# A change to a kernel

A Trainium2 kernel in raw Bass. Each change is traced through the code before it is run; then its result is given, and at the end why.

## The inputs

The reference program's inputs, by name, type and shape:

~~~text
x: float32 [64, 128, 256]
adj: int32 [64, 128, 128]
L0_gnn_Wq: float32 [256, 256]
L0_gnn_bq: float32 [256]
L0_gnn_Wk: float32 [256, 256]
L0_gnn_bk: float32 [256]
L0_gnn_Wv: float32 [256, 256]
L0_gnn_bv: float32 [256]
L0_gnn_Wo: float32 [256, 256]
L0_gnn_bo: float32 [256]
L0_gnn_gamma: float32 [256]
L0_gnn_beta: float32 [256]
L1_gnn_Wq: float32 [256, 256]
L1_gnn_bq: float32 [256]
L1_gnn_Wk: float32 [256, 256]
L1_gnn_bk: float32 [256]
L1_gnn_Wv: float32 [256, 256]
L1_gnn_bv: float32 [256]
L1_gnn_gamma: float32 [256]
L1_gnn_beta: float32 [256]
~~~

## The kernel

This version passes the check below. Parts that the changes do not touch are left out, as marked.

~~~python
from contextlib import ExitStack
import numpy as np
import concourse.bass as bass
from concourse import mybir
FP32 = mybir.dt.float32
F32R = mybir.dt.float32r
I32 = mybir.dt.int32
ALU = mybir.AluOpType
ACT = mybir.ActivationFunctionType
B, N, D, H = 64, 128, 256, 8
HD = D // H
G = 4
C = D // 128
T = 2 * N
PAIRS = B // 2
NUM_HOP = 4
ALPHA = 0.1
LN_EPS = 1e-05
SCALE = 1.0 / float(np.sqrt(HD))
MASKED = -1.0e30
BIG = 3.0e38
class Pair:
    def __init__(self, number):
        self.number = number
    def __add__(self, d):
        return Pair(self.number + d)
    def __sub__(self, d):
        return Pair(self.number - d)
    @property
    def parity(self):
        return self.number % 2
    @property
    def real(self):
        return 0 <= self.number < PAIRS
    @property
    def last_two(self):
        return PAIRS - 2 <= self.number < PAIRS
    def is_(self, number):
        return self.number == number
class Count:
    def __init__(self, sem, per):
        self.sem, self.per = sem, per
    def at(self, pair, j=None):
        j = self.per if j is None else j
        return max(0, self.per * pair.number + j)
class DmaCount:
    def __init__(self, sems):
        self.sems = sems
    def sem(self, pair):
        return self.sems[pair.parity]
    def at(self, pair):
        return 16 * max(0, pair.number // 2 + 1)
def two_layers(nc, x, x_t, adj, w, rows, cols, ident_d, out):
    ctx = ExitStack()
    with ctx:
        def sb(name, shape, dt=FP32):
            return ctx.enter_context(nc.sbuf_tensor(name, shape, dt))
        def bank(name, n=1):
            return ctx.enter_context(nc.psum_tensor(name, [128, 512 * n], FP32))
        def count(name, per=1):
            return Count(ctx.enter_context(nc.semaphore(name)), per)
        def sem(name):
            return ctx.enter_context(nc.semaphore(name))
        def over_bc(name):
            return [[[count(f"{name}{l}_{b}{c}") for c in range(C)] for b in range(2)] for l in range(2)]
        def over_j(name):
            return [count(f"{name}{j}") for j in range(NUM_HOP)]
        P0, P1 = Pair(0), Pair(1)
        Q, R = Pair(PAIRS - 2), Pair(PAIRS - 1)
        NW = 7
        w_raw = [sb(f"w_raw{i}", [128, C, D]) for i in range(4, NW)]
        w_hi = sb("w_hi", [128, NW, C, D], F32R)
        w_lo = sb("w_lo", [128, NW, C, D], F32R)
        NR, NC = 6, 7
        BO0, GA0, BE0, BV1, GA1, BE1 = range(NR)
        BQ0c, BK0c, BQ1c, BK1c, BV0c, BE0c, GA0c = range(NC)
        row = sb("row", [128, NR, D])
# ... lines 78 to 80 left out
        bo_row = sb("bo_row", [128, 1, D])
        r_row = sb("r_row", [128, 1, D])
        b1_col = sb("b1_col", [128, 2, C])
        ident = sb("ident", [128, 128])
        mhalf = sb("mhalf", [128, 2])
        xt_in = [sb(f"xt_in{i}", [128, C, T]) for i in range(2)]
        x_in = [sb(f"x_in{i}", [128, 2, D]) for i in range(2)]
        adj_in = [sb(f"adj_in{i}", [128, 2, N], I32) for i in range(2)]
        mask = [sb(f"mask{i}", [128, 2, N]) for i in range(2)]
        def raw(i):
            if i < 4:
                return pT1[1][:, i // 2, 4 * (i % 2):4 * (i % 2) + 4, :].rearrange("p (c o) n -> p c (o n)", c=C)
# ... lines 93 to 97 left out
        sm = [sb(f"sm{l}", [128, 2, H, N]) for l in range(2)]
        nmax = [sb(f"nmax{l}", [128, 2, H]) for l in range(2)]
        ex = [sb(f"ex{l}", [128, 2, H, N]) for l in range(2)]
        tot = [sb(f"tot{l}", [128, 2, H]) for l in range(2)]
        rec = [sb(f"rec{l}", [128, 2, H]) for l in range(2)]
        pr = [sb(f"pr{l}", [128, 2, H, N]) for l in range(2)]
        v0 = sb("v0", [128, 2, D])
        v1 = [sb("v1", [128, 2, D]), w_raw[1]]
        v = [[v0, v0], v1]
        z0s = [sb("z0s", [128, 2, D]), w_raw[0]]
        pT0 = sb("pT0", [128, 2, H, N])
        pT1 = [sb(f"pT1_{i}", [128, 2, H, N]) for i in range(2)]
        pT = [[pT0, pT0], pT1]
        bst = [sb(f"bst{l}", [128, 2, 6]) for l in range(2)]
        mv = [sb(f"mv{l}", [128, 2, 2]) for l in range(2)]
        ve = [sb(f"ve{l}", [128, 2]) for l in range(2)]
        rstd = [sb(f"rstd{l}", [128, 2]) for l in range(2)]
        oh = sb("oh", [128, 2 * C, N], F32R)
        ol = sb("ol", [128, 2 * C, N], F32R)
        xb = sb("xb", [128, 2, D])
        y0 = sb("y0", [128, 2, D])
        xn = [sb(f"xn{i}", [128, 2, D]) for i in range(2)]
        zf = [sb(f"zf{i}", [128, 2, D]) for i in range(4)]
# ... lines 121 to 127 stand in the diff
        ps_k = [F[2], F[1]]
        ps_v = [F[0], F[2]]
        ps_T = [[[F[3], F[3]], [F[2], F[1]]],
                [[F[0], F[3]], [F[1], F[3]]]]
        ps_av, ps_wo, ps_x1 = F[1], F[1], F[1]
# ... lines 133 to 135 left out
        qr = [count(f"q{l}_ready", 2) for l in range(2)]
        kr = [count(f"k{l}_ready", 2) for l in range(2)]
        vr = [count(f"v{l}_ready", 2) for l in range(2)]
        sr = [count(f"s{l}_ready") for l in range(2)]
# ... lines 140 to 143 left out
        hr = over_j("hopT_ready")
        zr = over_j("hop_ready")
        q_s = [count(f"q{l}_saved") for l in range(2)]
        exps = [[count(f"exp{l}_{b}_done", 4) for b in range(2)] for l in range(2)]
        oh_s = count("oh_saved")
        x1h_s = count("x1h_saved")
        hT_s = over_j("hopT_saved")
        k_s = [count(f"k{l}_saved") for l in range(2)]
        v_s = [count(f"v{l}_saved") for l in range(2)]
        mx = over_bc("masked")
        rec_s = [[count(f"rec{l}_{b}_done") for b in range(2)] for l in range(2)]
# ... lines 155 to 160 left out
        bn_s = [count(f"bn{l}_done") for l in range(2)]
        ag_s = [count(f"aggr{l}_done") for l in range(2)]
        ve_s = [count(f"var_eps{l}_done") for l in range(2)]
        xn_s = [count(f"xn{b}_done") for b in range(2)]
        on_s = [count(f"out{b}_normed") for b in range(2)]
        z_s = over_j("hop_saved")
        pT_s = over_bc("pT_saved")
        xb_s = count("xb_done")
        pr_s = [[count(f"probs{l}_{b}_done") for b in range(2)] for l in range(2)]
        rstd_s = [count(f"rstd{l}_done") for l in range(2)]
        z0_s = count("z0s_done")
        xg_s = count("xn_scaled")
        xr_s = count("residual_done")
        zf_s = count("zf_done")
        og_s = count("out_scaled")
        o_s = count("out_done")
        xt_s = DmaCount([sem("xt_even"), sem("xt_odd")])
        adj_s = DmaCount([sem("adj_even"), sem("adj_odd")])
        x_s = DmaCount([sem("x_even"), sem("x_odd")])
        st_s = DmaCount([sem("store_even"), sem("store_odd")])
        w_in = [sem(f"w_in{i}") for i in range(NW)]
        row_in = sem("rows_in")
        col_in = sem("columns_in")
        id_in = sem("ident_in")
        wh_s = sem("w_hi_done")
        wl_s = sem("w_lo_done")
        bq_s = sem("bq0s_done")
        sc_s = sem("spread_col_done")
        mh_s = sem("mhalf_done")
        fold_r = sem("folds_ready")
        rr_s = sem("r_row_begun")
# ... lines 192 to 197 stand in the diff
            return W_ORDER.index(i) + 1
        def run(step, begin, end):
            for t in range(begin, end):
                step(Pair(t))
        def both(r):
            return r.broadcast_to([128, 2, D])
# ... lines 204 to 206 left out
        def _(sp):
            def load_xt(p):
                if p.real:
                    sp.wait_ge(xl_s.sem, xl_s.at(p - 2))
                    sp.dma_start(xt_in[p.parity][:, :, :], x_t[bass.ds(p.number, 1)].rearrange("a p c t -> (a p) c t")
                                 ).then_inc(xt_s.sem(p), 16)
            def load_adj(p):
                if p.real:
                    sp.wait_ge(mask_s.sem, mask_s.at(p - 2))
                    sp.dma_start(adj_in[p.parity][:, :, :], adj[bass.ds(p.number * 2, 2)].rearrange("b n m -> n b m")
                                 ).then_inc(adj_s.sem(p), 16)
            def load_x(p):
                if p.real:
                    sp.wait_ge(xb_s.sem, xb_s.at(p - 2))
                    sp.dma_start(x_in[p.parity][:, :, :], x[bass.ds(p.number * 2, 2)].rearrange("b n d -> n b d")
                                 ).then_inc(x_s.sem(p), 16)
            def load_w(i):
                sp.dma_start(raw(i), w[i].rearrange("(c p) o -> p c o", p=128)).then_inc(w_in[i], 16)
            def store(p):
# ... lines 226 to 235 stand in the diff
            load_w(W_ORDER[1])
            sp.dma_start(col[:, :, :], cols).then_inc(col_in, 16)
            load_adj(P0)
            load_w(W_ORDER[2])
            sp.dma_start(ident[:, :], ident_d).then_inc(id_in, 16)
# ... lines 241 to 244 left out
            sp.dma_start(row[:, :, :], rows.partition_broadcast(128)).then_inc(row_in, 16)
            load_w(4)
            load_w(5)
            load_w(6)
            def step(t):
                load_xt(t + 2)
                store(t - 9)
                load_x(t + 1)
                load_adj(t + 2)
            run(step, 0, PAIRS + 9)
            for p in (Q, R):
                sp.wait_ge(st_s.sem(p), st_s.at(p) + 16)
        @block.tensor
        def _(pe):
            parts = ((0, 0), (0, 1), (1, 0))
            def free(*after):
                for saved, p in after:
                    if p.real:
                        pe.wait_ge(saved.sem, saved.at(p))
                        return
            def weight(p, i):
                if p.is_(0):
                    pe.wait_ge(wh_s, turn(i))
                    pe.wait_ge(wl_s, turn(i))
            def project_T(l, i, c, dst, done):
                x_p, w_p = (xh[l], xl[l]), (w_hi, w_lo)
                for n, (a, e) in enumerate(parts):
                    for kc in range(C):
                        last = nc.tensor.matmul(dst[:, c * T:(c + 1) * T], w_p[e][:, i, kc, c * 128:(c + 1) * 128],
                                                x_p[a][:, kc, :], start=(n == 0 and kc == 0),
                                                stop=(n == 2 and kc == C - 1))
                last.then_inc(done.sem, 1)
            def project(x_p, b, i, dst, done):
                w_p = (w_hi, w_lo)
                for n, (a, e) in enumerate(parts):
                    for kc in range(C):
                        last = nc.tensor.matmul(dst[:, b * D:(b + 1) * D], x_p[a](kc), w_p[e][:, i, kc, :],
                                                start=(n == 0 and kc == 0), stop=(n == 2 and kc == C - 1))
                last.then_inc(done.sem, 1)
# ... lines 284 to 306 left out
            def scores(l, p):
                if p.real:
                    pe.wait_ge(q_s[l].sem, q_s[l].at(p))
                    pe.wait_ge(k_s[l].sem, k_s[l].at(p))
                    for b in range(2):
                        for c in range(C):
                            for g in range(G):
                                r = slice(32 * g, 32 * g + 32)
                                o = 512 * g + (b * C + c) * N
                                last = nc.tensor.matmul(psS[:, o:o + N], qT[l][r, c, b * N:(b + 1) * N],
                                                        kT[l][r, c, b * N:(b + 1) * N], start=True, stop=True)
                    last.then_inc(sr[l].sem, 1)
            def turn_probs(l, b, c, p):
                if p.real:
# ... lines 321 to 323 left out
                    for g in range(G):
                        last = nc.tensor.transpose(ps_T[l][b][c][:, g * N:(g + 1) * N], pr[l][:, b, G * c + g, :],
                                                   ident[:, :])
                    last.then_inc(tr[l][b][c].sem, 1)
            def spread(p_T, dst, src, done):
                for b in range(2):
                    for c in range(C):
                        for g in range(G):
                            h = G * c + g
                            o = b * D + c * N
                            last = nc.tensor.matmul(dst[32 * g:32 * g + 32, o:o + N], src[:, b, h * HD:(h + 1) * HD],
                                                    p_T[:, b, h, :], start=True, stop=True)
                last.then_inc(done.sem, 1)
            def attend(p):
                if p.real:
                    pe.wait_ge(v_s[0].sem, v_s[0].at(p))
                    for saved in pT_s[0][0] + pT_s[0][1]:
                        pe.wait_ge(saved.sem, saved.at(p))
# ... lines 342 to 348 left out
            def turn_x1(p):
                if p.real:
                    for b in range(2):
                        pe.wait_ge(xn_s[b].sem, xn_s[b].at(p))
                    for kc in range(C):
                        for b in range(2):
                            o = kc * T + b * N
                            last = nc.tensor.transpose(ps_x1[:, o:o + N], xn[p.parity][:, b, kc * 128:(kc + 1) * 128],
                                                       ident[:, :])
                    last.then_inc(x1r.sem, 1)
            def hop(j, p):
                if p.real:
                    if j:
                        pe.wait_ge(z_s[j - 1].sem, z_s[j - 1].at(p))
                    else:
                        pe.wait_ge(v_s[1].sem, v_s[1].at(p))
                        for saved in pT_s[1][0] + pT_s[1][1]:
                            pe.wait_ge(saved.sem, saved.at(p))
                    spread(pT1[p.parity], ps_h[j], z[p.parity] if j else v1[p.parity], hr[j])
            def turn_hop(j, p):
                if p.real:
                    pe.wait_ge(hT_s[j].sem, hT_s[j].at(p))
                    for b in range(2):
                        for c in range(C):
# ... lines 373 to 378 stand in the diff
                    pe.wait_ge(w_in[i], 16)
                    for kc in range(C):
                        last = nc.tensor.matmul((ps_fold_bo, ps_fold)[n][:, :D], spread_col[:, n, kc, :],
                                                raw(i)[:, kc, :], start=(kc == 0), stop=(kc == C - 1))
                    last.then_inc(fold_r, 1)
                for n, i in ((0, 4), (1, 5)):
                    pe.wait_ge(w_in[i], 16)
                    for c in range(C):
                        o = D + n * C + c
                        for kc in range(C):
                            last = nc.tensor.matmul(ps_fold[:, o:o + 1], raw(i)[:, kc, c * 128:(c + 1) * 128],
                                                    col[:, BE0c, kc:kc + 1], start=(kc == 0), stop=(kc == C - 1))
                last.then_inc(fold_r, 1)
            def begin():
# ... lines 393 to 401 left out
                free((v_s[0], Pair(0)))
# ... lines 403 to 646 left out
            def end():
# ... lines 648 to 814 left out
                hop(1, Pair(29))
# ... lines 816 to 819 left out
                free((hT_s[1], Pair(29)))
                turn_hop(3, Pair(28))
                free((hT_s[3], Pair(28)))
                values(1, 0, Pair(31))
                free((z_s[2], Pair(28)))
                turn_hop(1, Pair(29))
                free((z_s[3], Pair(28)))
                turn_probs(1, 0, 1, Pair(30))
                values(1, 1, Pair(31))
                free((z_s[1], Pair(29)))
# ... lines 830 to 832 left out
                free((v_s[1], Pair(31)))
                hop(2, Pair(29))
                free((pT_s[1][0][0], Pair(30)))
                hop(0, Pair(30))
                free((hT_s[2], Pair(29)))
                turn_hop(0, Pair(30))
                free((hT_s[0], Pair(30)))
                turn_hop(2, Pair(29))
                free((pT_s[1][1][1], Pair(30)))
                hop(1, Pair(30))
                free((z_s[0], Pair(30)))
                hop(3, Pair(29))
                free((z_s[2], Pair(29)))
                turn_hop(1, Pair(30))
                free((hT_s[1], Pair(30)))
                turn_probs(1, 0, 1, Pair(31))
                free((z_s[1], Pair(30)))
                turn_probs(1, 0, 0, Pair(31))
                free((pT_s[1][1][0], Pair(30)))
                turn_probs(1, 1, 0, Pair(31))
                free((pT_s[1][0][1], Pair(31)))
                turn_probs(1, 1, 1, Pair(31))
                free((hT_s[3], Pair(29)))
# ... lines 856 to 883 stand in the diff
        @block.scalar
        def _(act):
            def round_w(i):
                act.wait_ge(w_in[i], 16)
                if i < 4:
                    nc.scalar.activation(w_hi[:, i, :, :], raw(i), ACT.Copy).then_inc(wh_s, 1)
                else:
                    for kc in range(C):
                        last = nc.scalar.activation(w_hi[:, i, kc, :], raw(i)[:, kc, :], ACT.Copy,
                                                    scale=col[:, GA0c, kc:kc + 1])
                    last.then_inc(wh_s, 1)
            def save_v(l, p):
                if p.real:
                    act.wait_ge(vr[l].sem, vr[l].at(p))
                    if l:
                        act.wait_ge(hr[0].sem, hr[0].at(p - 2))
                        act.wait_ge(z0_s.sem, z0_s.at(p - 2))
                    else:
                        act.wait_ge(avr.sem, avr.at(p - 1))
                    nc.scalar.activation(v[l][p.parity][:, :, :], ps_v[l][:, :].rearrange("p (b d) -> p b d", b=2), ACT.Copy
                                         ).then_inc(v_s[l].sem, 1)
            def split_hi(p):
                if p.real:
                    act.wait_ge(xt_s.sem(p), xt_s.at(p))
                    act.wait_ge(vr[0].sem, vr[0].at(p - 1))
                    nc.scalar.activation(xh[0][:, :, :], xt_in[p.parity][:, :, :], ACT.Copy).then_inc(xh_s.sem, 1)
# ... lines 910 to 919 left out
            def save_pT(l, b, c, p):
                if p.real:
                    act.wait_ge(tr[l][b][c].sem, tr[l][b][c].at(p))
                    if l:
                        act.wait_ge(hr[NUM_HOP - 1].sem, hr[NUM_HOP - 1].at(p - 2))
# ... lines 925 to 941 left out
            def save_hop(j, p):
                if p.real:
                    act.wait_ge(hr[j].sem, hr[j].at(p))
                    if j == 0:
                        act.wait_ge(zr[NUM_HOP - 1].sem, zr[NUM_HOP - 1].at(p - 2))
                    nc.scalar.activation(hT[p.parity][:, :, :], ps_h[j][:, :].rearrange("p (a n) -> p a n", n=N),
                                         ACT.Copy, scale=1.0 - ALPHA).then_inc(hT_s[j].sem, 1)
# ... lines 949 to 1107 left out
            def end():
# ... lines 1109 to 1181 left out
                save_hop(1, Pair(28))
                save_hop(3, Pair(27))
# ... lines 1184 to 1193 left out
                save_hop(2, Pair(28))
# ... lines 1195 to 1198 left out
                save_hop(1, Pair(29))
                save_hop(3, Pair(28))
# ... lines 1201 to 1209 left out
                save_hop(2, Pair(29))
# ... lines 1211 to 1213 left out
                exp_two(1, 1, 0, 0, Pair(31))
                save_hop(1, Pair(30))
                save_hop(3, Pair(29))
                save_pT(1, 0, 1, Pair(31))
                save_pT(1, 0, 0, Pair(31))
# ... lines 1219 to 1228 stand in the diff
        @block.vector
        def _(dve):
            def split_w(i):
                dve.wait_ge(wh_s, turn(i))
                if i < 4:
                    nc.vector.tensor_tensor(w_lo[:, i, :, :], raw(i), w_hi[:, i, :, :].bitcast(FP32),
                                            ALU.subtract).then_inc(wl_s, 1)
                else:
                    for kc in range(C):
                        last = nc.vector.scalar_tensor_tensor(
                            out=w_lo[:, i, kc, :], in0=raw(i)[:, kc, :], scalar=col[:, GA0c, kc:kc + 1],
                            in1=w_hi[:, i, kc, :].bitcast(FP32), op0=ALU.mult, op1=ALU.subtract)
                    last.then_inc(wl_s, 1)
            def split_hi(p):
                if p.real:
                    dve.wait_ge(xt_s.sem(p), xt_s.at(p))
                    dve.wait_ge(vr[0].sem, vr[0].at(p - 1))
                    nc.vector.tensor_copy(xh[0][:, :, :], xt_in[p.parity][:, :, :]).then_inc(xh_s.sem, 1)
            def split_lo(p):
                if p.real:
                    dve.wait_ge(xh_s.sem, xh_s.at(p))
                    nc.vector.tensor_tensor(xl[0][:, :, :], xt_in[p.parity][:, :, :], xh[0][:, :, :].bitcast(FP32),
                                            ALU.subtract).then_inc(xl_s.sem, 1)
            def make_mask(p, last=(1, 0)):
                if p.real:
                    dve.wait_ge(adj_s.sem(p), adj_s.at(p))
                    read = mx[1][last[0]][last[1]]
                    dve.wait_ge(read.sem, read.at(p - 2))
                    nc.vector.tensor_scalar(mask[p.parity][:, :, :], adj_in[p.parity][:, :, :], 0.0, MASKED,
                                            ALU.is_equal, ALU.mult).then_inc(mask_s.sem, 1)
            def save_q(l, p):
                if p.real:
                    if p.is_(0):
# ... lines 1262 to 1265 left out
                    if l:
                        last = nc.vector.tensor_tensor(qT[l][:, :, :], raw, along(b1_col[:, 0, :]), ALU.add)
                    else:
                        last = nc.vector.scalar_tensor_tensor(out=qT[l][:, :, :], in0=raw, scalar=SCALE,
                                                              in1=along(bq0s[:, :]), op0=ALU.mult, op1=ALU.add)
                    last.then_inc(q_s[l].sem, 1)
# ... lines 1272 to 1280 left out
            def mask_scores(l, b, c, p):
                if p.real:
# ... lines 1283 to 1285 left out
                    for g in range(G):
                        h, o = G * c + g, 512 * g + (b * C + c) * N
                        last = nc.vector.tensor_tensor_reduce(
                            sm[l][:, b, h, :], psS[:, o:o + N], mask[p.parity][:, b, :], -1.0, BIG,
                            ALU.add, ALU.min, nmax[l][:, b, h:h + 1])
                    last.then_inc(mx[l][b][c].sem, 1)
# ... lines 1292 to 1296 left out
            def save_hop(j, p):
                if p.real:
                    dve.wait_ge(hr[j].sem, hr[j].at(p))
                    if j == 0:
                        dve.wait_ge(zr[NUM_HOP - 1].sem, zr[NUM_HOP - 1].at(p - 2))
                    nc.vector.tensor_scalar(hT[p.parity][:, :, :], ps_h[j][:, :].rearrange("p (a n) -> p a n", n=N),
                                            1.0 - ALPHA, None, ALU.mult).then_inc(hT_s[j].sem, 1)
# ... lines 1304 to 1315 left out
            def save_y(p):
                if p.real:
                    dve.wait_ge(wor.sem, wor.at(p))
                    dve.wait_ge(xb_s.sem, xb_s.at(p))
                    for used in xn_s:
                        dve.wait_ge(used.sem, used.at(p - 1))
                    nc.vector.tensor_tensor(y0[:, :, :], ps_wo[:, :].rearrange("p (b d) -> p b d", b=2), xb[:, :, :],
                                            ALU.add).then_inc(y_s.sem, 1)
            def statistics(l, p):
                if p.real:
                    if l:
                        dve.wait_ge(z_s[NUM_HOP - 1].sem, z_s[NUM_HOP - 1].at(p))
                    else:
                        dve.wait_ge(y_s.sem, y_s.at(p))
                    y = y1[p.parity] if l else y0
                    for b in range(2):
                        last = nc.vector.bn_stats(bst[l][:, b, :], y[:, b, :])
                    last.then_inc(bn_s[l].sem, 1)
            def aggregate(l, p):
                if p.real:
                    dve.wait_ge(bn_s[l].sem, bn_s[l].at(p))
                    for b in range(2):
                        if l and (p - 1).last_two:
                            dve.wait_ge(end_s[b], 1)
                        else:
                            used = (on_s if l else xn_s)[b]
                            dve.wait_ge(used.sem, used.at(p - 1))
                    for b in range(2):
                        last = nc.vector.bn_aggr(mv[l][:, b, :], bst[l][:, b, :])
                    last.then_inc(ag_s[l].sem, 1)
            def add_eps(l, p):
                if p.real:
                    dve.wait_ge(ag_s[l].sem, ag_s[l].at(p))
                    dve.wait_ge(rstd_s[l].sem, rstd_s[l].at(p - 1))
                    nc.vector.tensor_scalar(ve[l][:, :], mv[l][:, :, 1], LN_EPS, None, ALU.add).then_inc(ve_s[l].sem, 1)
            def normalise(l, b, p):
# ... lines 1352 to 1359 stand in the diff
                        y, dst, done = y0, xn[p.parity], xn_s[b]
                    nc.vector.tensor_scalar(dst[:, b, :], y[:, b, :], mv[l][:, b, 0:1], rstd[l][:, b:b + 1],
                                            ALU.subtract, ALU.mult).then_inc(done.sem, 1)
# ... lines 1363 to 1375 stand in the diff
                if p.real:
                    dve.wait_ge(zr[j].sem, zr[j].at(p))
                    if j == NUM_HOP - 1:
                        dve.wait_ge(zf_s.sem, zf_s.at(p))
                        for used in on_s:
                            dve.wait_ge(used.sem, used.at(p - 2))
                        dst, add = y1[p.parity], zf[p.number % 4]
                    else:
                        if j == 0:
                            dve.wait_ge(z0_s.sem, z0_s.at(p))
                            dve.wait_ge(hr[NUM_HOP - 1].sem, hr[NUM_HOP - 1].at(p - 2))
# ... lines 1387 to 1392 stand in the diff
                    dve.wait_ge(row_in, 16)
                    nc.vector.tensor_tensor(bo_row[:, 0, :], ps_fold_bo[:, :D], row[:, BO0, :], ALU.add
                                            ).then_inc(fold_s, 1)
                elif n == 1:
                    nc.vector.tensor_tensor(r_row[:, 0, :], ps_fold[:, :D], row[:, BE0, :], ALU.add
                                            ).then_inc(rr_s, 1)
                    dve.wait_ge(rr_s, 1)
                    nc.vector.tensor_tensor(r_row[:, 0, :], r_row[:, 0, :], row[:, BV1, :], ALU.add).then_inc(fold_s, 1)
                else:
                    nc.vector.tensor_tensor(b1_col[:, :, :], ps_fold[:, D:D + 2 * C].rearrange("p (w c) -> p w c", w=2),
                                            col[:, BQ1c:BK1c + 1, :], ALU.add).then_inc(fold_s, 1)
# ... lines 1404 to 1407 left out
            nc.vector.tensor_scalar(bq0s[:, :], col[:, BQ0c, :], SCALE, None, ALU.mult).then_inc(bq_s, 1)
# ... lines 1409 to 1596 left out
            def end():
# ... lines 1598 to 1647 left out
                add_hop(3, Pair(27))
                save_y(Pair(31))
                statistics(0, Pair(31))
                aggregate(0, Pair(31))
                add_eps(0, Pair(31))
                add_hop(1, Pair(28))
                statistics(1, Pair(27))
                normalise(0, 0, Pair(31))
                normalise(1, 0, Pair(26))
                normalise(0, 1, Pair(31))
                normalise(1, 1, Pair(26))
                aggregate(1, Pair(27))
                save_hop(0, Pair(29))
                add_eps(1, Pair(27))
                save_x1l(Pair(31))
                add_hop(0, Pair(29))
                add_hop(2, Pair(28))
                normalise(1, 0, Pair(27))
                reciprocals(1, 0, Pair(30))
                reciprocals(1, 1, Pair(30))
                normalise(1, 1, Pair(27))
# ... lines 1669 to 1671 left out
                add_hop(3, Pair(28))
                add_hop(1, Pair(29))
# ... lines 1674 to 1676 left out
                statistics(1, Pair(28))
                aggregate(1, Pair(28))
                save_hop(0, Pair(30))
                reciprocals(1, 0, Pair(31))
                add_eps(1, Pair(28))
                add_hop(0, Pair(30))
                add_hop(2, Pair(29))
                reciprocals(1, 1, Pair(31))
                add_hop(1, Pair(30))
# ... lines 1686 to 1717 stand in the diff
        @block.gpsimd
        def _(pool):
            nc.gpsimd.memset(mhalf[:, :], -0.5).then_inc(mh_s, 1)
            pool.wait_ge(mh_s, 1)
            def probabilities(l, b, p):
                if p.real:
# ... lines 1724 to 1726 left out
                    nc.gpsimd.tensor_tensor(pr[l][:, b, :, :], ex[l][:, b, :, :],
                                            rec[l][:, b, :].unsqueeze(2).broadcast_to([128, H, N]), ALU.mult
                                            ).then_inc(pr_s[l][b].sem, 1)
            def inverse_root(l, p):
                if p.real:
                    pool.wait_ge(ve_s[l].sem, ve_s[l].at(p))
                    for b in range(2):
                        if l and (p - 1).last_two:
                            pool.wait_ge(end_s[b], 1)
                        else:
                            used = (on_s if l else xn_s)[b]
                            pool.wait_ge(used.sem, used.at(p - 1))
                    nc.gpsimd.tensor_tensor(rstd[l][:, :], ve[l][:, :], mhalf[:, :], ALU.pow).then_inc(rstd_s[l].sem, 1)
            def add_bias(p):
                if p.real:
                    if p.is_(0):
# ... lines 1743 to 1745 left out
                    nc.gpsimd.tensor_tensor(xb[:, :, :], x_in[p.parity][:, :, :], both(bo_row[:, :, :]), ALU.add
                                            ).then_inc(xb_s.sem, 1)
            def scale_residual(p):
                if p.real:
                    if p.is_(0):
# ... lines 1751 to 1753 left out
                    pool.wait_ge(z_s[NUM_HOP - 1].sem, z_s[NUM_HOP - 1].at(p - 4))
                    nc.gpsimd.tensor_tensor(zf[p.number % 4][:, :, :], xn[p.parity][:, :, :], both(row[:, GA0:GA0 + 1, :]),
                                            ALU.mult).then_inc(xg_s.sem, 1)
            def shift_residual(p):
                if p.real:
                    if p.is_(0):
                        pool.wait_ge(fold_s, 2)
                    pool.wait_ge(xg_s.sem, xg_s.at(p))
                    nc.gpsimd.tensor_tensor(zf[p.number % 4][:, :, :], zf[p.number % 4][:, :, :], both(r_row[:, :, :]), ALU.add
                                            ).then_inc(xr_s.sem, 1)
            def restart_term(p):
                if p.real:
                    pool.wait_ge(v_s[1].sem, v_s[1].at(p))
                    pool.wait_ge(z_s[NUM_HOP - 2].sem, z_s[NUM_HOP - 2].at(p - 2))
                    pool.wait_ge(zf_s.sem, zf_s.at(p - 2))
                    nc.gpsimd.tensor_scalar(z0s[p.parity][:, :, :], v1[p.parity][:, :, :], ALPHA, 0.0, ALU.mult, ALU.add
                                            ).then_inc(z0_s.sem, 1)
            def last_term(p):
                if p.real:
                    pool.wait_ge(z0_s.sem, z0_s.at(p))
                    pool.wait_ge(xr_s.sem, xr_s.at(p))
                    nc.gpsimd.tensor_tensor(zf[p.number % 4][:, :, :], z0s[p.parity][:, :, :], zf[p.number % 4][:, :, :], ALU.add
                                            ).then_inc(zf_s.sem, 1)
            def scale_out(p):
# ... lines 1778 to 1790 stand in the diff
                probabilities(0, 1, Pair(0))
                add_bias(Pair(1))
                inverse_root(0, Pair(0))
                scale_residual(Pair(0))
                probabilities(0, 1, Pair(1))
                probabilities(0, 0, Pair(1))
                inverse_root(0, Pair(1))
# ... lines 1798 to 1809 left out
                inverse_root(0, Pair(2))
# ... lines 1811 to 1820 left out
                inverse_root(0, Pair(3))
# ... lines 1822 to 1828 left out
                inverse_root(0, Pair(4))
# ... lines 1830 to 1851 left out
            def end():
                inverse_root(1, Pair(24))
                restart_term(Pair(28))
                scale_out(Pair(24))
                shift_out(Pair(23))
                inverse_root(1, Pair(25))
                probabilities(0, 0, Pair(31))
                inverse_root(0, Pair(30))
# ... lines 1860 to 1863 left out
                inverse_root(1, Pair(26))
                scale_out(Pair(25))
# ... lines 1866 to 1869 left out
                shift_out(Pair(24))
                inverse_root(0, Pair(31))
                scale_residual(Pair(31))
                shift_out(Pair(25))
                inverse_root(1, Pair(27))
# ... lines 1875 to 1877 left out
                scale_out(Pair(26))
# ... lines 1879 to 1881 left out
                scale_out(Pair(27))
# ... lines 1883 to 1885 left out
                inverse_root(1, Pair(28))
                shift_out(Pair(26))
                scale_out(Pair(28))
                last_term(Pair(30))
                last_term(Pair(31))
                shift_out(Pair(27))
                shift_out(Pair(28))
# ... lines 1893 to 1904 stand in the diff
def kernel(**inputs):
    from concourse import bacc
    from concourse.bass_utils import run_bass_kernel_spmd
    def arr(name):
        return np.ascontiguousarray(inputs[name])
# ... lines 1910 to 1924 left out
    out = nc.dram_tensor("out", (B, N, D), FP32, kind="ExternalOutput").ap()
# ... lines 1926 to 1928 left out
~~~

## The check

Each version is built for the chip and then run in the instruction-level simulator with its race detector on. The run must end, and the outputs must be finite and agree with the reference within bounds. A version can fail by a data race, a semaphore race, a deadlock, NaN or inf, wrong values, a read of memory that it has not written, or a refusal by the build. The simulator fills memory that was never written with NaN and refuses most reads of bytes that still belong to an earlier tile.

## Change 1, to the kernel above

~~~diff
--- before.py
+++ after.py
@@ -121,7 +121,7 @@
         hT = [sb(f"hT{i}", [128, 2 * C, N]) for i in range(2)]
         z = [sb(f"z{i}", [128, 2, D]) for i in range(2)]
         y1 = [sb(f"y1_{i}", [128, 2, D]) for i in range(2)]
-        o_t = [sb(f"o_t{i}", [128, 2, D]) for i in range(2)]
+        o_t = [sb(f"o_t{i}", [128, 2, D]) for i in range(4)]
         psS = bank("psS", 4)
         F = [bank(f"psF{i}") for i in range(4)]
         ps_q = [F[0], F[3]]
@@ -192,6 +192,12 @@
         fold_s = sem("folds_saved")
         scaled_s = [sem(f"last_scaled{b}") for b in range(2)]
         end_s = [sem(f"last_out{b}") for b in range(2)]
+        hop_r = [sem(f"last_hop{b}_ready") for b in range(2)]
+        hop_s = [sem(f"last_hop{b}_saved") for b in range(2)]
+        bn_b = [sem(f"last_bn{b}_done") for b in range(2)]
+        ag_b = [sem(f"last_aggr{b}_done") for b in range(2)]
+        ve_b = [sem(f"last_var_eps{b}_done") for b in range(2)]
+        rstd_b = [sem(f"last_rstd{b}_done") for b in range(2)]
         block = ctx.enter_context(nc.Block())
         W_ORDER = (0, 1, 2, 3, 4, 5, 6)
         def turn(i):
@@ -226,10 +232,10 @@
                 if p.last_two:
                     for b in range(2):
                         sp.wait_ge(end_s[b], p.number - Q.number + 1)
-                        sp.dma_start(out[p.number * 2 + b], o_t[p.parity][:, b, :]).then_inc(st_s.sem(p), 16)
+                        sp.dma_start(out[p.number * 2 + b], o_t[p.number % 4][:, b, :]).then_inc(st_s.sem(p), 16)
                 elif p.real:
                     sp.wait_ge(o_s.sem, o_s.at(p))
-                    sp.dma_start(out[bass.ds(p.number * 2, 2)].rearrange("b n d -> n b d"), o_t[p.parity][:, :, :]
+                    sp.dma_start(out[bass.ds(p.number * 2, 2)].rearrange("b n d -> n b d"), o_t[p.number % 4][:, :, :]
                                  ).then_inc(st_s.sem(p), 16)
             load_xt(P0)
             load_w(W_ORDER[0])
@@ -373,6 +379,19 @@
                             o = b * D + c * 128
                             last = nc.tensor.transpose(ps_u[j][:, o:o + 128], hT[p.parity][:, b * C + c, :], ident[:, :])
                     last.then_inc(zr[j].sem, 1)
+            def last_hop(j, b):
+                if j:
+                    pe.wait_ge(hop_s[b], j)
+                else:
+                    pe.wait_ge(v_s[1].sem, v_s[1].at(R))
+                    for saved in pT_s[1][b]:
+                        pe.wait_ge(saved.sem, saved.at(R))
+                src = z[R.parity] if j else v1[R.parity]
+                for h in range(H):
+                    o = 512 * b + h * HD
+                    last = nc.tensor.matmul(psS[:, o:o + HD], pT1[R.parity][:, b, h, :], src[:, b, h * HD:(h + 1) * HD],
+                                            start=True, stop=True)
+                last.then_inc(hop_r[b], 1)
             def folds():
                 pe.wait_ge(sc_s, 1)
                 for n, i in ((0, 3), (1, 6)):
@@ -856,28 +875,20 @@
                 hop(2, Pair(30))
                 free((pT_s[1][1][1], Pair(31)))
                 turn_hop(3, Pair(29))
-                free((pT_s[1][0][0], Pair(31)))
-                hop(0, Pair(31))
+                last_hop(0, 0)
+                last_hop(0, 1)
                 free((hT_s[2], Pair(30)))
-                turn_hop(0, Pair(31))
-                free((hT_s[0], Pair(31)))
                 turn_hop(2, Pair(30))
+                last_hop(1, 0)
+                last_hop(1, 1)
                 free((z_s[3], Pair(29)))
-                hop(1, Pair(31))
-                free((z_s[0], Pair(31)))
                 hop(3, Pair(30))
-                free((z_s[2], Pair(30)))
-                turn_hop(1, Pair(31))
-                free((hT_s[1], Pair(31)))
+                last_hop(2, 0)
+                last_hop(2, 1)
+                free((hT_s[3], Pair(30)))
                 turn_hop(3, Pair(30))
-                free((hT_s[3], Pair(30)))
-                hop(2, Pair(31))
-                free((z_s[1], Pair(31)))
-                turn_hop(2, Pair(31))
-                free((hT_s[2], Pair(31)))
-                hop(3, Pair(31))
-                free((z_s[3], Pair(30)))
-                turn_hop(3, Pair(31))
+                last_hop(3, 0)
+                last_hop(3, 1)
             begin()
             run(step, 7, PAIRS)
             end()
@@ -1219,10 +1230,7 @@
                 save_pT(1, 1, 1, Pair(31))
                 save_pT(1, 1, 0, Pair(31))
                 save_hop(2, Pair(30))
-                save_hop(1, Pair(31))
                 save_hop(3, Pair(30))
-                save_hop(2, Pair(31))
-                save_hop(3, Pair(31))
             begin()
             run(step, 7, PAIRS)
             end()
@@ -1352,8 +1360,8 @@
                 if p.real and not (l and p.last_two):
                     dve.wait_ge(rstd_s[l].sem, rstd_s[l].at(p))
                     if l:
-                        dve.wait_ge(st_s.sem(p), st_s.at(p - 2))
-                        y, dst, done = y1[p.parity], o_t[p.parity], on_s[b]
+                        dve.wait_ge(st_s.sem(p), st_s.at(p - 4))
+                        y, dst, done = y1[p.parity], o_t[p.number % 4], on_s[b]
                     else:
                         dve.wait_ge(x1r.sem, x1r.at(p - 2))
                         dve.wait_ge(xg_s.sem, xg_s.at(p - 2))
@@ -1363,13 +1371,14 @@
             def finish(b, p):
                 if p.last_two:
                     n = p.number - Q.number + 1
-                    dve.wait_ge(rstd_s[1].sem, rstd_s[1].at(p))
-                    dve.wait_ge(st_s.sem(p), st_s.at(p - 2))
-                    nc.vector.scalar_tensor_tensor(out=o_t[p.parity][:, b, :], in0=y1[p.parity][:, b, :],
+                    dve.wait_ge(*((ag_b[b], 1) if p.is_(R.number) else (ag_s[1].sem, ag_s[1].at(p))))
+                    dve.wait_ge(st_s.sem(p), st_s.at(p - 4))
+                    nc.vector.scalar_tensor_tensor(out=o_t[p.number % 4][:, b, :], in0=y1[p.parity][:, b, :],
                                                    scalar=mv[1][:, b, 0:1], in1=row[:, GA1, :],
                                                    op0=ALU.subtract, op1=ALU.mult).then_inc(scaled_s[b], 1)
                     dve.wait_ge(scaled_s[b], n)
-                    nc.vector.scalar_tensor_tensor(out=o_t[p.parity][:, b, :], in0=o_t[p.parity][:, b, :],
+                    dve.wait_ge(*((rstd_b[b], 1) if p.is_(R.number) else (rstd_s[1].sem, rstd_s[1].at(p))))
+                    nc.vector.scalar_tensor_tensor(out=o_t[p.number % 4][:, b, :], in0=o_t[p.number % 4][:, b, :],
                                                    scalar=rstd[1][:, b:b + 1], in1=row[:, BE1, :],
                                                    op0=ALU.mult, op1=ALU.add).then_inc(end_s[b], 1)
             def add_hop(j, p):
@@ -1387,6 +1396,32 @@
                         dst, add = z[p.parity], z0s[p.parity]
                     nc.vector.tensor_tensor(dst[:, :, :], ps_u[j][:, :].rearrange("p (b d) -> p b d", b=2), add[:, :, :],
                                             ALU.add).then_inc(z_s[j].sem, 1)
+            def take_hop(j, b):
+                dve.wait_ge(hop_r[b], j + 1)
+                src = psS[:, 512 * b:512 * b + D]
+                if j < NUM_HOP - 1:
+                    if j == 0:
+                        dve.wait_ge(z0_s.sem, z0_s.at(R))
+                        dve.wait_ge(hr[NUM_HOP - 1].sem, hr[NUM_HOP - 1].at(R - 2))
+                    dst, add = z[R.parity], z0s[R.parity]
+                else:
+                    dve.wait_ge(zf_s.sem, zf_s.at(R))
+                    for used in on_s:
+                        dve.wait_ge(used.sem, used.at(R - 2))
+                    dst, add = y1[R.parity], zf[R.number % 4]
+                nc.vector.scalar_tensor_tensor(out=dst[:, b, :], in0=src, scalar=1.0 - ALPHA, in1=add[:, b, :],
+                                               op0=ALU.mult, op1=ALU.add).then_inc(hop_s[b], 1)
+            def last_statistics(b):
+                dve.wait_ge(hop_s[b], NUM_HOP)
+                nc.vector.bn_stats(bst[1][:, b, :], y1[R.parity][:, b, :]).then_inc(bn_b[b], 1)
+            def last_aggregate(b):
+                dve.wait_ge(bn_b[b], 1)
+                dve.wait_ge(end_s[b], 1)
+                nc.vector.bn_aggr(mv[1][:, b, :], bst[1][:, b, :]).then_inc(ag_b[b], 1)
+            def last_eps(b):
+                dve.wait_ge(ag_b[b], 1)
+                dve.wait_ge(rstd_s[1].sem, rstd_s[1].at(Q))
+                nc.vector.tensor_scalar(ve[1][:, b:b + 1], mv[1][:, b, 1:2], LN_EPS, None, ALU.add).then_inc(ve_b[b], 1)
             def save_fold(n):
                 dve.wait_ge(fold_r, 3 if n else 1)
                 if n == 0:
@@ -1686,32 +1721,34 @@
                 normalise(1, 0, Pair(28))
                 normalise(1, 1, Pair(28))
                 add_hop(3, Pair(29))
-                save_hop(0, Pair(31))
+                take_hop(0, 0)
+                take_hop(0, 1)
                 statistics(1, Pair(29))
                 aggregate(1, Pair(29))
-                add_hop(0, Pair(31))
                 add_hop(2, Pair(30))
                 add_eps(1, Pair(29))
-                add_hop(1, Pair(31))
-                add_hop(3, Pair(30))
+                take_hop(1, 0)
+                take_hop(1, 1)
                 normalise(1, 1, Pair(29))
                 normalise(1, 0, Pair(29))
+                take_hop(2, 0)
+                take_hop(2, 1)
+                add_hop(3, Pair(30))
                 statistics(1, Pair(30))
                 aggregate(1, Pair(30))
-                add_hop(2, Pair(31))
                 add_eps(1, Pair(30))
-                normalise(1, 0, Pair(30))
                 finish(0, Pair(30))
-                normalise(1, 1, Pair(30))
                 finish(1, Pair(30))
-                add_hop(3, Pair(31))
-                statistics(1, Pair(31))
-                aggregate(1, Pair(31))
-                add_eps(1, Pair(31))
-                normalise(1, 1, Pair(31))
+                take_hop(3, 0)
+                last_statistics(0)
+                take_hop(3, 1)
+                last_aggregate(0)
+                last_statistics(1)
+                last_eps(0)
+                last_aggregate(1)
+                last_eps(1)
+                finish(0, Pair(31))
                 finish(1, Pair(31))
-                normalise(1, 0, Pair(31))
-                finish(0, Pair(31))
             begin()
             run(step, 7, PAIRS)
             end()
@@ -1778,13 +1815,18 @@
                 if p.real and not p.last_two:
                     for b in range(2):
                         pool.wait_ge(on_s[b].sem, on_s[b].at(p))
-                    nc.gpsimd.tensor_tensor(o_t[p.parity][:, :, :], o_t[p.parity][:, :, :], both(row[:, GA1:GA1 + 1, :]),
+                    nc.gpsimd.tensor_tensor(o_t[p.number % 4][:, :, :], o_t[p.number % 4][:, :, :], both(row[:, GA1:GA1 + 1, :]),
                                             ALU.mult).then_inc(og_s.sem, 1)
             def shift_out(p):
                 if p.real and not p.last_two:
                     pool.wait_ge(og_s.sem, og_s.at(p))
-                    nc.gpsimd.tensor_tensor(o_t[p.parity][:, :, :], o_t[p.parity][:, :, :], both(row[:, BE1:BE1 + 1, :]),
+                    nc.gpsimd.tensor_tensor(o_t[p.number % 4][:, :, :], o_t[p.number % 4][:, :, :], both(row[:, BE1:BE1 + 1, :]),
                                             ALU.add).then_inc(o_s.sem, 1)
+            def last_root(b):
+                pool.wait_ge(ve_b[b], 1)
+                pool.wait_ge(end_s[b], 1)
+                nc.gpsimd.tensor_tensor(rstd[1][:, b:b + 1], ve[1][:, b:b + 1], mhalf[:, b:b + 1], ALU.pow
+                                        ).then_inc(rstd_b[b], 1)
             def begin():
                 add_bias(Pair(0))
                 probabilities(0, 0, Pair(0))
@@ -1893,12 +1935,9 @@
                 inverse_root(1, Pair(29))
                 scale_out(Pair(29))
                 inverse_root(1, Pair(30))
-                scale_out(Pair(30))
                 shift_out(Pair(29))
-                inverse_root(1, Pair(31))
-                scale_out(Pair(31))
-                shift_out(Pair(30))
-                shift_out(Pair(31))
+                last_root(0)
+                last_root(1)
             begin()
             run(step, 7, PAIRS)
             end()
~~~

### Trace

1. Hunks in order.
   - `o_t` goes from 2 to 4 buffers of [128, 2, D].
   - Six semaphore pairs are added: `hop_r`, `hop_s`, `bn_b`, `ag_b`, `ve_b`, `rstd_b`.
   - `store` reads `o_t[p.number % 4]`; `st_s` is unchanged.
   - PE `last_hop(j, b)` is new: it writes `psS` columns 512b to 512b+255.
   - The PE tail drops hop and turn_hop of pair 31 with their `free` lines.
   - The ACT tail drops three `save_hop` of pair 31.
   - `normalise` and `finish` index `o_t` by 4 and wait `st_s.at(p - 4)`; `finish` uses `ag_b`, `rstd_b`.
   - `take_hop`, `last_statistics`, `last_aggregate`, `last_eps` are added on DVE and its tail is reordered.
   - Pool gets the 4-deep index and `last_root`; its tail is trimmed.

2. Space and operands. Two more buffers of 2·256·4 = 2048 bytes add 4 KiB per partition. The printed large tensors, with omitted ones estimated, come to about 190 KiB, clear of the roughly 208 KiB usable. `take_hop` has one PSUM input and one SBUF input; `last_root` works on SBUF only. All are legal.

3. Value of `last_hop`. The old `spread` gave (src.T @ pT) as [32, N] and transposed it later. The new matmul takes `pT1[...][:, b, h, :]` as stationary and `src[:, b, h*HD:(h+1)*HD]` as moving, giving [n, 32] = Σ_m pT[m, n]·src[m, d] at o = 512b + 32h. h = 7 ends at 512b + 256, inside a bank. Each matmul is one complete group, so `start=True` clearing the bank's bits loses no data. `take_hop` computes 0.9·psum + z0s, or + zf for j = 3. The arithmetic matches.

4. Does `last_hop(0, 0)` hit bank 0 while DVE still reads scores there? Bank 0 holds g = 0 scores for both b. Earlier on PE, `turn_probs(1, 1, 0, Pair(31))` and `turn_probs(1, 1, 1, Pair(31))` are issued, but their opening waits are omitted. The printed `free((pT_s[1][1][1], Pair(31)))` covers one b = 1 half, and `save_pT` waits for the transposes. Probabilities for b = 1 are written whole per b, from exponents of masked scores. That chain puts the b = 1 mask reads first; the b = 0 waits stand in `last_hop` itself. No collision appears.

5. Reuse of `psS` and `z[1]` across hops. `last_hop(1, 0)` waits `hop_s[0] >= 1`, which `take_hop(0, 0)` raises after reading bank 0 and writing z. `take_hop(1, 0)` waits `hop_r[0] >= 2`, so `last_hop(1, 0)` has finished reading z. The last trip, j = 3, waits 3 and 4 in the same way. Pair 29's readers of `z[1]` are closed by `hr[3].at(29)`.

6. Removed PE frees. `ps_T[1][0][0]` is F[0]; its `free` before `hop(0, 31)` is gone, but `last_hop(0, 0)` waits both `pT_s[1][0]`. `last_hop(0, 1)` waits `pT_s[1][1]`, which covers F[1] and F[3]. `ps_h` and `ps_u` are omitted; the remaining frees `hT_s[2]` of 30 and `z_s[3]` of 29 still precede `hop(3, 30)` and `turn_hop(3, 30)`. No printed conflict results.

7. Tail statistics. `bst[1][:, 0]` is overwritten after `finish(0, 30)` waited `ag_s[1].at(30)`, so pair 30's aggregate is over. `mv[1][:, b]` is overwritten after `end_s[b] >= 1`, which also follows rstd 30 and hence `add_eps`. `ve` waits `rstd_s[1].at(30)`. `rstd[1][:, b]` is written by `last_root` after `end_s[b] >= 1`, and `finish(b, 31)` waits `rstd_b[b]`. Each new name has its writer before its reader.

8. Could the tail wait in a circle? PE `last_hop(1)` needs `take_hop(0)`, placed before DVE's pair 30 work. `hop(3, 30)` needs `add_hop(2, 30)`, placed before `take_hop(1)`. `take_hop(2)` needs `last_hop(2)`, which precedes `turn_hop(3, 30)` on PE. Pool reaches `inverse_root(1, 30)` after `scale_out(29)`, needing `normalise` 29, which sits earlier on DVE. `finish(0, 31)` needs `last_root(0)`, which needs `last_eps(0)`, placed before it. `z_s` at 31 is no longer raised, and no printed wait asks for it. No cycle.

9. Store semaphores. `st_s` still has two, chosen by `p.parity`, and `at(p) = 16 * max(0, p.number // 2 + 1)`. For p = 0 to 3, `at(p - 4)` is 0: right for fresh buffers. For p = 4 it is `at(0)` = 16 on `store_even`. For p = 29 it is `at(25)` = 16·13 = 208 on `store_odd`; pair 25 is the 13th odd store (1, 3, ..., 25). The totals are right.

10. Which stores can be in flight at that wait? Before, `normalise(1, b, p)` waited `at(p - 2)`, so store p, following it through `on_s`, `og_s` and `o_s`, could start only once store p − 2 had landed: one transfer in flight per semaphore. Now store 27 follows only `st_s.at(23)`. Store 25 and store 27 may therefore both be open, both raising `store_odd`.

11. Is store 27 held back until the wait for 25 is over? On Pool, `shift_out(Pair(27))` comes before `inverse_root(1, Pair(29))`, and `normalise` of 29 waits `rstd_s` of 29 before waiting `st_s >= 208`. So `o_s` can already admit store 27, and SP may have issued it. Does SP order the two? `store` waits only `o_s`, and the printed loads wait `xl_s`, `mask_s` and `xb_s`. The only printed waits on `st_s` are in `normalise`, `finish` and the closing SP loop. Pair 28 waits the other semaphore. Nothing forces store 25 complete before store 27 starts.

12. Consequence. The Trainium skill's DMA page states that completion is not FIFO per issuing engine, and that two DMAs in flight on one semaphore can let a wait pass early because the later one's engine increments fill the count. Here increments of store 27 can lift `store_odd` to 208 while store 25 still reads `o_t[1]`; `normalise(1, 1, 29)` then overwrites it. At p = 31, `finish` waits 224 for store 27 with store 29 possibly open. The closing SP waits ask for the total (272), so they are sound.

13. Weighing. The new hop chain, its PSUM reuse and the split statistics all close. The 4-deep `o_t` over two parity semaphores does not: a wait for store p − 4 can be met by increments of store p − 2, perhaps from the steady loop on. An overwrite of `o_t` is the data-side result of that same ambiguity, and the ambiguous wait comes first. The forecast is a report of a semaphore race on `store_even` or `store_odd`.

Verdict before the run: it fails with a semaphore race (chance of passing: 10 in 100).

### Result

The version failed with a semaphore race.

~~~text
SemaphoreRace: DVE (I-18411) waits for semaphore $203 store_odd >= 176, which can be met by SP (I-295) (incremented it to 176) and also by SP (I-301) (incremented it to 192): on hardware the wait may pass after either.
~~~

## Trying a fix

Steps 11 and 12 found this fault. The DVE's `store_odd >= 176` is `at(21)`, the wait of pair 25; SP's I-295 and I-301 are stores 21 and 23, raising it to 176 and 192. Each of the four `o_t` buffers needs its own store semaphore.

~~~diff
--- before.py
+++ after.py
@@ -48,7 +48,7 @@
         self.sems = sems
     def sem(self, pair):
-        return self.sems[pair.parity]
+        return self.sems[pair.number % len(self.sems)]
     def at(self, pair):
-        return 16 * max(0, pair.number // 2 + 1)
+        return 16 * max(0, pair.number // len(self.sems) + 1)
 def two_layers(nc, x, x_t, adj, w, rows, cols, ident_d, out):
     ctx = ExitStack()
@@ -178,5 +178,5 @@
         adj_s = DmaCount([sem("adj_even"), sem("adj_odd")])
         x_s = DmaCount([sem("x_even"), sem("x_odd")])
-        st_s = DmaCount([sem("store_even"), sem("store_odd")])
+        st_s = DmaCount([sem(f"store{i}") for i in range(4)])
         w_in = [sem(f"w_in{i}") for i in range(NW)]
         row_in = sem("rows_in")
~~~

Store p + 4 follows the waits for store p through `on_s`, `og_s` and `o_s`, or through `end_s` in the tail, so no later increment can stand in. The closing waits become 128 + 16 = 144, matching seven single stores and two halves. The two-semaphore loads keep their counts. Two more semaphores must fit, and a tail race may have been hidden; both look unlikely, so a pass is expected. Chance of passing: 86 in 100.

The patched version ran through, but was refused by a rule of the check.

~~~text
stores: the program may end before its outputs are written: each DMA to an output signals a semaphore, and the program waits for its last value: ['out']
~~~

### A second try, on top of the first

The run ended without the race on `store_odd`, so the first cause stands, but its patch fell short. The new message says the program may end before `out` is written, because the last value of each store semaphore must be waited for. The closing SP loop runs over `Q` and `R` only, pairs 30 and 31, which now use semaphores 2 and 3. Under two semaphores these two covered every store. Semaphores 0 and 1 end with pairs 28 and 29, and nothing waits for those: stores 0, 4, ..., 28 and 1, 5, ..., 29 are eight each, so each ends at 8 · 16 = 128, which is `at(28)` and `at(29)`. SP has to wait for both. They get no extra 16, since only the last two pairs store in halves.

~~~diff
--- before.py
+++ after.py
@@ -261,4 +261,6 @@
             for p in (Q, R):
                 sp.wait_ge(st_s.sem(p), st_s.at(p) + 16)
+            for p in (Q - 2, Q - 1):
+                sp.wait_ge(st_s.sem(p), st_s.at(p))
         @block.tensor
         def _(pe):
~~~

SP now waits for 128, 128, 144 and 144, the last value of each of the four store semaphores, so no store to `out` can be open at the end. All the stores are issued before these waits, so they cannot block one. No count or buffer changes otherwise. The previous run got through to this rule, though a later comparison of values could still fail; a pass is likely. Chance of passing: 94 in 100.

The patched version passed the check.

The pass confirms both tries: the patched version cures the fault, and no line of the change is given back. "needs its own store semaphore" is too strong: an SP wait for store p − 2 before store p would also order the increments, but would narrow the overlap of stores. "follows the waits for store p" is also too strong for the tail: the first half of store 30 or 31 follows the wait in `finish(0, p)` but not the one in `finish(1, p)`. It is safe there because it is ordered after the increments that both waits count. No printed place needs the same mending. The patched version was not run on a chip.

## Why change 1 failed

The rule that decides the case comes from the Trainium skill's DMA page: two DMAs in flight on one semaphore can let a wait pass before the earlier one has landed, since completion is not FIFO per issuing engine. An increment that a wait did not count, and that could fill its count, is safe only if ordered after the wait or after the increments it counted.

In the passing kernel `at(p - 2)` gave that order: the next store on the same semaphore followed the wait through `on_s`, `og_s` and `o_s`, or, for pairs 30 and 31, followed the counted increments through `end_s`.

The second rule is the check's: each semaphore that a store to `out` raises has to be waited for at its last value before the program ends.

A chip could be harmed by the first fault: `normalise` could overwrite an `o_t` buffer that an open store still reads.

The trace in hindsight. The forecast was right and the cause is the real one; steps 10 to 12 decided it, with stores 25 and 27 as their example.

Step 10, "one transfer in flight per semaphore": false for pairs 30 and 31, whose `store` issues two DMAs on one semaphore.

Step 8, "placed before DVE's pair 30 work": false, since `add_hop(0, Pair(30))` and `add_hop(1, Pair(30))` precede `take_hop(0, 0)`.

Step 13, "from the steady loop on", is a guess, since the DVE steady loop is left out, and the message does not bear it out: the first wait reported is that of pair 25.

Step 12 found the closing SP waits sound, which holds for two semaphores; with four, pairs 28 and 29 have to be waited for as well.

Steps 2, 4 and 6 lean on left-out lines. The pass of the patched version settles the space, PSUM reuse and deadlock doubts for the build and the simulator only.

To carry over. When a ring of store buffers is deepened and its reuse wait moves to an older store, check that a store which the wait does not count cannot raise its semaphore while a store which it counts is still in flight. If the number of semaphores that stores to an output raise grows for that, check that the closing waits cover the last value of each.
